# A change to a kernel

A Trainium2 kernel in raw Bass for eight cores. Each change is traced through the code before it is run; then its result is given, and at the end why.

## The inputs

From the reference program:

~~~python
kernel_name = 'mk_sandwich_d1_jaxref_2048_db4f90'
def setup_inputs(seed: int = 0):
    np.random.seed(seed)
    _w = jnp.asarray
    def _L0_attn_setup():
        import jax, jax.numpy as jnp
        import numpy as np
        N_HEADS = 32
        N_KV_HEADS = 8
        ROPE_THETA = 10000.0
        def _rope(x):
            B, S, H, D = x.shape
            inv_freq = 1.0 / ROPE_THETA ** (jnp.arange(0, D, 2, dtype=jnp.float32) / D)
            ang = jnp.arange(S, dtype=jnp.float32)[:, None] * inv_freq[None, :]
            cos = jnp.cos(ang)[None, :, None, :].astype(x.dtype)
            sin = jnp.sin(ang)[None, :, None, :].astype(x.dtype)
            x1 = x[..., 0::2]
            x2 = x[..., 1::2]
            r1 = x1 * cos - x2 * sin
            r2 = x1 * sin + x2 * cos
            return jnp.stack([r1, r2], axis=-1).reshape(B, S, H, D)
        key = jax.random.key(seed)
        ks = jax.random.split(key, 5)
        dim, kv_dim = (2048, 512)
        B, S = (2, 1024)
        s = 0.02
        return {'x': jax.random.normal(ks[0], (B, S, dim), dtype=jnp.float32), 'wq': jax.random.normal(ks[1], (dim, dim), dtype=jnp.float32) * s, 'wk': jax.random.normal(ks[2], (dim, kv_dim), dtype=jnp.float32) * s, 'wv': jax.random.normal(ks[3], (dim, kv_dim), dtype=jnp.float32) * s, 'wo': jax.random.normal(ks[4], (dim, dim), dtype=jnp.float32) * s}
    _L0_attn_in = _L0_attn_setup()
    def _L0_ffn_setup():
        import jax, jax.numpy as jnp
        import numpy as np
        @jax.custom_vjp
        def ste_sign(x):
            return jnp.sign(x)
        def _ste_fwd(x):
            return (jnp.sign(x), None)
        def _ste_bwd(_, g):
            return (g,)
        ste_sign.defvjp(_ste_fwd, _ste_bwd)
        D_MODEL = 2048
        D_HIDDEN = 8192
        key = jax.random.key(seed)
        k_x, k_up, k_dn = jax.random.split(key, 3)
        x = jax.random.normal(k_x, (2, 2048, D_MODEL), dtype=jnp.float32)
        up_weight = jax.random.normal(k_up, (D_HIDDEN, D_MODEL), dtype=jnp.float32) * 0.02
        down_weight = jax.random.normal(k_dn, (D_MODEL, D_HIDDEN), dtype=jnp.float32) * 0.02
        up_scale = jnp.ones((D_HIDDEN,), dtype=jnp.float32)
        down_scale = jnp.ones((D_MODEL,), dtype=jnp.float32)
        output_scale = jnp.ones((1,), dtype=jnp.float32)
        return {'x': x, 'up_weight': up_weight, 'down_weight': down_weight, 'up_scale': up_scale, 'down_scale': down_scale, 'output_scale': output_scale}
    _L0_ffn_in = _L0_ffn_setup()
    _d = {
        "L0_attn_x": _L0_attn_in["x"],
        "L0_attn_wq": _L0_attn_in["wq"],
        "L0_attn_wk": _L0_attn_in["wk"],
        "L0_attn_wv": _L0_attn_in["wv"],
        "L0_attn_wo": _L0_attn_in["wo"],
        "L0_ffn_up_weight": _L0_ffn_in["up_weight"],
        "L0_ffn_down_weight": _L0_ffn_in["down_weight"],
        "L0_ffn_up_scale": _L0_ffn_in["up_scale"],
        "L0_ffn_down_scale": _L0_ffn_in["down_scale"],
        "L0_ffn_output_scale": _L0_ffn_in["output_scale"],
    }
    _x0 = _d["L0_attn_x"]
    _d["L0_attn_x"] = jax.random.normal(jax.random.fold_in(jax.random.key(seed), 1), (2, 4096, 2048), dtype=_x0.dtype)
    del _x0
    return _d
~~~

## The kernel

This version passes the check below. Parts that the changes do not touch are left out, as marked.

~~~python
import numpy as np
from contextlib import ExitStack
import concourse.bass as bass
import concourse.mybir as mybir
from concourse.bass_utils import run_bass_kernel_spmd
F32 = mybir.dt.float32
BF16 = mybir.dt.bfloat16
AF = mybir.ActivationFunctionType
ALU = mybir.AluOpType
ENGINES = ("sync", "gpsimd", "tensor", "vector", "scalar")
KB = 1024
NT = 32
class Prog:
    def __init__(self, nc, block, stack):
        self.nc = nc
        self.block = block
        self.stack = stack
        self.buf = {e: [] for e in ENGINES}
        self.cnt = {}
        self.sems = {}
        self.seen = {e: {} for e in ENGINES}
    def sem(self, name):
        self.sems[name] = self.stack.enter_context(self.nc.semaphore(name))
        self.cnt[name] = 0
    def do(self, eng, fn, sig=None, inc=1):
        if sig is None:
            self.buf[eng].append(("op", fn, None, 0))
            return None
        self.cnt[sig] += inc
        self.buf[eng].append(("op", fn, sig, inc))
        return (sig, self.cnt[sig])
    def wait(self, eng, *toks):
        for tok in toks:
            if tok is None:
                continue
            sig, val = tok
            if val <= 0 or self.seen[eng].get(sig, 0) >= val:
                continue
            self.seen[eng][sig] = val
            self.buf[eng].append(("wait", sig, val))
    def now(self, sig):
        return (sig, self.cnt[sig])
    def v(self, fn):
        return self.do("vector", fn, "v")
    def s(self, fn):
        return self.do("scalar", fn, "s")
    def mm(self, out, lhsT, rhs, start, stop, sig=False):
        return self.do("tensor", lambda e: e.matmul(out, lhsT, rhs, start=start, stop=stop),
                       "t" if sig else None)
    def tr(self, out, in_, ident, sig=False):
        return self.do("tensor", lambda e: e.transpose(out, in_, ident), "t" if sig else None)
    def dma(self, eng, out, in_, sig):
        return self.do(eng, lambda e: e.dma_start(out=out, in_=in_), sig, 16)
    def flush(self):
# ... lines 55 to 70 left out
def build_nc():
    nc = bass.Bass("TRN2", target_bir_lowering=False)
    x = nc.dram_tensor("x", [4096, 2048], F32, kind="ExternalInput")
    wq = nc.dram_tensor("wq", [4 * 128, 8192], F32, kind="ExternalInput")
    wkv = nc.dram_tensor("wkv", [2 * 128, 8192], F32, kind="ExternalInput")
    wo = nc.dram_tensor("wo", [4 * 128, 8192], F32, kind="ExternalInput")
    upw = nc.dram_tensor("upw", [2048, 8192], F32, kind="ExternalInput")
    dnw = nc.dram_tensor("dnw", [2048, 8192], F32, kind="ExternalInput")
    ups = nc.dram_tensor("ups", [128, 64], F32, kind="ExternalInput")
    dns = nc.dram_tensor("dns", [1, 2048], F32, kind="ExternalInput")
    outsc = nc.dram_tensor("outsc", [1, 1], F32, kind="ExternalInput")
    csn = nc.dram_tensor("csn", [4096, 96], F32, kind="ExternalInput")
    ident = nc.dram_tensor("ident", [128, 128], F32, kind="ExternalInput")
    out = nc.dram_tensor("out", [1024, 2048], F32, kind="ExternalOutput")
    xr2sp = nc.dram_tensor("xr2sp", [1024, 2048], F32, kind="Internal")
    xsp = nc.dram_tensor("xsp", [24 * 128, 2048], BF16, kind="Internal")
    base = ((nc.sbuf_base + 63) // 64) * 64
    def at(name, kb, cols, dt, parts=128):
        return nc.alloc_sbuf_tensor_at(name, [parts, cols], dt, offset=base + int(kb * KB))
    stack = ExitStack()
    with stack, nc.Block() as block:
# ... lines 92 to 102 left out
        outs_sb = at("outs_sb", 0.625, 1, F32)
        bst = [at(f"bst{i}", 0.6875 + 0.125 * i, 24, F32) for i in range(2)]
        mv = [at(f"mv{i}", 0.9375 + 0.0625 * i, 8, F32) for i in range(2)]
        cs_own = at("cs_own", 1.0625, 8 * 96, F32)
        Z = 4.125
        KT = at("KT", Z, 4 * 4096, BF16)
        VT = at("VT", Z + 32, 4 * 32 * 192, BF16)
        xnT_own = at("xnT_own", Z + 80, 16 * 1024, BF16)
        aoT = [at(f"aoT{i}", Z + 128 + 16 * i, 16 * 512, BF16) for i in range(2)]
        QT = [[at(f"QT{h}{i}", Z + 160 + 8 * h + 4 * i, 4 * 512, BF16) for i in range(2)] for h in range(2)]
        wstg = [at(f"wstg{i}", Z + kb, 2048, F32) for i, kb in enumerate((184, 68, 160, 168))]
        wkv0 = at("wkv0", Z + 112, 16 * 512, BF16)
        wq0 = [at(f"wq0_{i}", Z + 128 + 16 * i, 16 * 512, BF16) for i in range(2)]
        xb = [at(f"xb{i}", Z + kb, 2048, F32) for i, kb in enumerate((16, 24, 184, 68))]
        xn = [at(f"xn{i}", Z + 176 + 4 * i, 2048, BF16) for i in range(2)]
        xnT_rg = [at(f"xnT_rg{i}", Z + 56 + 4 * i, 2048, BF16) for i in range(3)]
        rpS = [at(f"rpS{i}", Z + 192 + 2 * i, 512, F32) for i in range(2)]
        kS = [at(f"kS{i}", Z + 196 + 0.5 * i, 256, BF16) for i in range(2)]
        qS = [at(f"qS{i}", Z + 197 + i, 512, BF16) for i in range(2)]
        cs_rg = [at(f"cs_rg{i}", Z + 199 + 0.375 * i, 96, F32) for i in range(4)]
        wqA = at("wqA", Z + 112, 16 * 512, BF16)
        W2 = at("W2", Z + 176, 16 * 512, BF16)
        xnT_rl = [at(f"xnT_rl{i}", Z + 136 + 4 * i, 2048, BF16) for i in range(2)]
        rpF = [at(f"rpF{i}", Z + 152 + i, 256, F32) for i in range(2)]
        kvF = at("kvF", Z + 154, 512, F32)
        kqF = at("kqF", Z + 156, 1024, BF16)
        cs_f = [at(f"cs_f{i}", Z + 158 + 0.375 * i, 96, F32) for i in range(4)]
        NE = 4
        ex = [at(f"ex{i}", Z + 192 + 2 * i, 1024, BF16) for i in range(NE)]
        nsA = at("nsA", Z + 200, 512, F32)
        den = at("den", Z + 202, 256, F32)
        wo0 = at("wo0", Z + 80, 16 * 512, BF16)
        xn2T = [at("xn2Ta", Z + 96, 16 * 512, BF16), at("xn2Tb", Z + 32, 16 * 512, BF16)]
        yF = [at(f"yF{i}", Z + 112 + 8 * i, 2048, F32) for i in range(2)]
        xn2F = at("xn2F", Z + 160, 2048, BF16)
# ... lines 138 to 153 left out
        tpP = [ps0.enter_context(nc.psum_tensor(f"tpP{i}", [128, 1024], BF16)) for i in range(2)]
        kvP = [ps0.enter_context(nc.psum_tensor(f"kvP{i}", [128, 512], F32)) for i in range(2)]
        qP = [ps0.enter_context(nc.psum_tensor(f"qP{i}", [128, 512], F32)) for i in range(2)]
        ktP = ps0.enter_context(nc.psum_tensor("ktP", [128, 512], BF16))
        qtP = ps0.enter_context(nc.psum_tensor("qtP", [128, 512], BF16))
        t_eb = p.v(lambda e: e.memset(ebias[:], -20.0))
        t_eps = p.v(lambda e: e.memset(epsb[:], 1e-5))
        t_id = p.dma("gpsimd", id_bf[:], ident[:], "idl")
        t_ones = p.do("gpsimd", lambda e: e.memset(
            bass.AP(VT, 64, [[32 * 768, 128], [192, 64], [1, 64]]), 1.0), "g")
        t_x = [None] * NT
        xb_free = [None] * 4
        def load_x(t):
            if t >= NT:
                return
            p.wait("sync", xb_free[t % 4])
            t_x[t] = p.dma("sync", xb[t % 4][:], x[t * 128:(t + 1) * 128, :], "x%d" % (t % 4))
        def load_w(k):
            return p.dma("sync", wstg[k][:], wkv[0:128, k * 2048:(k + 1) * 2048], "sg%d" % k)
        def cast_w(k, t_l, eng):
            p.wait(eng, t_l)
# ... lines 175 to 186 left out
        t_xn = [None] * NT
# ... lines 188 to 205 left out
        def stats(t):
            if t >= NT:
                return
            b = t % 2
            p.wait("vector", t_x[t], bst_free[b])
            t_st = [p.v(lambda e, k=k: e.bn_stats(bst[b][:, k * 6:k * 6 + 6],
                                                  xb[t % 4][:, k * 512:(k + 1) * 512])) for k in range(4)]
            p.wait("vector", *t_st)
            t_ag[t] = p.v(lambda e: e.bn_aggr(mv[b][:, 0:2], bst[b][:]))
            p.wait("vector", t_ag[t])
            t_ng[t] = p.v(lambda e: e.tensor_scalar(mv[b][:, 5:6], mv[b][:, 0:1], -1.0, None, ALU.mult))
        def norm(t):
            if t >= NT:
                return
            b = t % 2
            ln_rstd(b, t_ag[t], t_ng[t])
            p.wait("scalar", t_x[t], xn_free[b])
            t_xn[t] = p.s(lambda e: e.activation(xn[b][:], xb[t % 4][:], AF.Identity,
                                                 bias=mv[b][:, 4:5], scale=mv[b][:, 3:4]))
            bst_free[b] = t_xn[t]
            xb_free[t % 4] = t_xn[t]
# ... lines 227 to 230 left out
        def turn(t):
            if t >= NT:
                return
            b = t % 2
            own = t < 8
            toks = []
            for h in range(2):
                p.wait("tensor", t_xn[t], tp_free[h], t_id)
                t_tp = None
                for j in range(8):
                    ic = h * 8 + j
                    t_tp = p.tr(tpP[h][:, j * 128:(j + 1) * 128], xn[b][:, ic * 128:(ic + 1) * 128],
                                id_bf[:], sig=(j == 7))
                xn_free[b] = t_tp
                if own:
                    dst = bass.AP(xnT_own, h * 8 * 1024 + t * 128, [[16 * 1024, 128], [1024, 8], [1, 128]])
                else:
                    dst = xnT_rg[t % 3][:, h * 1024:(h + 1) * 1024].rearrange("p (i c) -> p i c", c=128)
                p.wait("scalar", t_tp)
                if not own:
                    p.wait("scalar", rg_free[t % 3], t_xs[t - 3], *t_w0)
                tp_free[h] = p.s(lambda e, h=h, dst=dst: e.copy(
                    dst, tpP[h][:].rearrange("p (i c) -> p i c", c=128)))
                toks.append(tp_free[h])
            t_ev[t] = toks
        def spill(t):
            if 8 <= t < NT:
                p.wait("sync", *t_ev[t])
                t_xs[t] = p.dma("sync", xsp[(t - 8) * 128:(t - 7) * 128, :], xnT_rg[t % 3][:], "xs%d" % (t % 3))
        cs_free = [None] * 4
        rp_free = [None]
        def rope(src, n, cs, cso, dst, dst_free, rp, t_src, t_cs, at_=0):
            row = cs.shape[1]
            h = n // 64
            cosA = bass.AP(cs, cso, [[row, 128], [0, h], [1, 32], [0, 2]])
            sinA = bass.AP(cs, cso + 32, [[row, 128], [0, h], [2, 32], [1, 2]])
            col = src[1]
            swap = bass.AP(src[0], col + 1, [[512, 128], [64, h], [2, 32], [-1, 2]])
            p.wait("vector", t_src, t_cs, rp_free[0])
            p.v(lambda e: e.tensor_tensor(rp[0][:, 0:n].rearrange("p (h f q) -> p h f q", h=h, q=2),
                                          src[0][:, col:col + n].rearrange("p (h f q) -> p h f q", h=h, q=2),
                                          cosA, ALU.mult))
            t_b = p.v(lambda e: e.tensor_tensor(rp[1][:, 0:n].rearrange("p (h f q) -> p h f q", h=h, q=2),
                                                swap, sinA, ALU.mult))
            p.wait("vector", t_b, dst_free)
            rp_free[0] = p.v(lambda e: e.tensor_add(dst[:, at_:at_ + n], rp[0][:, 0:n], rp[1][:, 0:n]))
            return t_b, rp_free[0]
        def flip(src, n, dst, t_src, pool, pool_free):
            p.wait("tensor", t_src, pool_free)
            t_f = None
            for j in range(n // 128):
                t_f = p.tr(pool[:, j * 128:(j + 1) * 128], src[:, j * 128:(j + 1) * 128], id_bf[:],
                           sig=(j == n // 128 - 1))
            p.wait("vector", t_f)
            return t_f, p.v(lambda e: e.tensor_copy(dst, pool[:, 0:n].rearrange("p (j c) -> p j c", c=128)))
        def kt_dst(blk, t):
            return bass.AP(KT, blk * 8192 + t * 128, [[4 * 4096, 128], [4096, 2], [1, 128]])
        def vt_dst(blk, t):
            return bass.AP(VT, blk * 12288 + t * 192, [[32 * 768, 128], [6144, 2], [128, 2], [1, 64]])
        def qt_dst(b, t):
            return bass.AP(QT[t // 4][b % 2], (t % 4) * 128, [[4 * 512, 128], [512, 4], [1, 128]])
        t_kv = [None] * NT
        t_rk = [None] * NT
        kv_free = [[None, None], [None, None]]
        kS_free = [None, None]
# ... lines 296 to 299 left out
        def xnT_of(t, ic):
            if t < 8:
                return xnT_own[:, ic * 1024 + t * 128: ic * 1024 + t * 128 + 128]
            return xnT_rg[t % 3][:, ic * 128:(ic + 1) * 128]
        def kv_mm(t):
            b = t % 2
            p.wait("tensor", *kv_free[b])
            for ic in range(16):
                p.wait("tensor", t_ev[t][ic // 8], t_w0[ic // 4])
                t_kv[t] = p.mm(kvP[b][:], xnT_of(t, ic), wkv0[:, ic * 512:(ic + 1) * 512],
                               ic == 0, ic == 15, sig=(ic == 15))
            rg_free[t % 3] = t_kv[t]
        def kv_out(t):
            b = t % 2
            if t < 8:
                t_b, t_rk[t] = rope((kvP[b], 0), 256, cs_own, t * 96, kS[b], kS_free[b], rpS, t_kv[t], t_cso)
            else:
                t_b, t_rk[t] = rope((kvP[b], 0), 256, cs_rg[t % 4], 0, kS[b], kS_free[b], rpS, t_kv[t], t_csr[t])
                cs_free[t % 4] = t_b
            t_vt[0] = t_vt[1] = p.v(lambda e: e.tensor_copy(
                vt_dst(0, t), kvP[b][:, 256:512].rearrange("p (g a c) -> p g a c", g=2, a=2)))
            kv_free[b] = [t_b, t_vt[0]]
        def load_cs(t):
            if t < 8 or t >= NT:
                return
            p.wait("gpsimd", cs_free[t % 4])
            t_csr[t] = p.dma("gpsimd", cs_rg[t % 4][:], csn[t * 128:(t + 1) * 128, :], "cs%d" % (t % 4))
        def k_flip(t):
            kS_free[t % 2], kt_free[0] = flip(kS[t % 2], 256, kt_dst(0, t), t_rk[t], ktP, kt_free[0])
            t_kt[0] = t_kt[1] = kt_free[0]
        t_q0 = [None] * 16
        t_rq0 = [None] * 16
        q_free = [None, None]
        qS_free = [None, None]
        qt_free = [None]
        t_qt = {}
        def q0_mm(i):
            b, t = i // 8, i % 8
            p.wait("tensor", t_wq0[b], q_free[i % 2])
            for ic in range(16):
                t_q0[i] = p.mm(qP[i % 2][:], xnT_own[:, ic * 1024 + t * 128: ic * 1024 + t * 128 + 128],
                               wq0[b][:, ic * 512:(ic + 1) * 512], ic == 0, ic == 15, sig=(ic == 15))
        def q0_rope(i):
            q_free[i % 2], t_rq0[i] = rope((qP[i % 2], 0), 512, cs_own, (i % 8) * 96, qS[i % 2], qS_free[i % 2],
                                           rpS, t_q0[i], t_cso)
        def q0_flip(i):
            qS_free[i % 2], qt_free[0] = flip(qS[i % 2], 512, qt_dst(i // 8, i % 8), t_rq0[i], qtP, qt_free[0])
            t_qt[i // 8, i % 8] = qt_free[0]
        t_wq0 = [None, None]
        def load_wq0(b, after):
            p.wait("gpsimd", after)
            for k in range(4):
                t_wq0[b] = p.dma("gpsimd", wq0[b][:, k * 2048:(k + 1) * 2048],
                                 wq[b * 128:(b + 1) * 128, k * 2048:(k + 1) * 2048], "wql")
        t_w0 = [None] * 4
        stats(0)
        norm(0)
        turn(0)
        t_w0[0] = xb_free[2] = cast_w(0, l_w[0], "vector")
        load_x(2)
# ... lines 360 to 371 left out
        stats(3)
        qi = q_flipped = 0
        for t in range(NT):
            kv_mm(t)
            norm(t + 3)
            load_x(t + 7)
            turn(t + 2)
            spill(t + 2)
            if t == 1:
                load_wq0(0, t_xn[3])
                for c in range(8, 12):
                    load_cs(c)
            if t >= 1:
                k_flip(t - 1)
            if qi > q_flipped:
                q0_flip(qi - 1)
                q_flipped = qi
            kv_out(t)
            stats(t + 4)
            load_cs(t + 4 if t >= 8 else 0)
            if t == 8:
                load_wq0(1, t_kv[8])
            if t >= 8 and qi < 16 and t % 3 != 2:
                q0_mm(qi)
                q0_rope(qi)
                qi += 1
        k_flip(NT - 1)
        if qi == 16 and (1, 7) not in t_qt:
            q0_flip(15)
        p.wait("gpsimd", p.now("s"), p.now("t"), p.now("xs0"), p.now("xs1"), p.now("xs2"))
        t_ones2 = p.do("gpsimd", lambda e: e.memset(
            bass.AP(VT, 64 * 192 + 64, [[32 * 768, 128], [192, 64], [1, 64]]), 1.0), "g")
        stage1 = (p.now("v"), p.now("s"), p.now("t"))
        p.wait("tensor", *stage1)
        ps0.close()
        ps2 = stack.enter_context(ExitStack())
        sc = [ps2.enter_context(nc.psum_tensor(f"sc{i}", [128, 1024], F32)) for i in range(3)]
        pv = ps2.enter_context(nc.psum_tensor("pv", [128, 512], F32))
        fP = ps2.enter_context(nc.psum_tensor("fP", [128, 512], F32))
# ... lines 411 to 413 left out
        NS = len(steps)
        t_s = [None] * NS
        t_e = [None] * NS
        t_pv = [None] * NS
        pv_free = [None]
        qt_used = {}
        now = [0]
        vec = [0.0]
        def s_mm(s):
            if s >= NS:
                return
            hf, pi, qs, k2 = steps[s]
            pp, j = pi // 4, pi % 4
            if k2 == 0 and qs == 0 and j == 0:
                for t in range(4 * hf, 4 * hf + 4):
                    p.wait("tensor", t_qt[pp, t])
            if s >= 3:
                p.wait("tensor", t_e[s - 3])
                p.wait("tensor", t_kt[pp], t_vt[pp])
            q_ = QT[hf][pp % 2]
            for c in range(2):
                for r in range(2):
                    k0 = pp * 4096 + (2 * k2 + c) * 128
                    t_s[s] = p.mm(sc[s % 3][:, r * 512 + c * 256:r * 512 + c * 256 + 256],
                                  KT[64 * r:64 * r + 64, k0:k0 + 128],
                                  q_[64 * r:64 * r + 64, j * 512 + qs * 256:j * 512 + qs * 256 + 256],
                                  True, True, sig=(c == 1 and r == 1))
            qt_used[hf, pp] = t_s[s]
        def s_exp(s):
            if s >= NS:
                return
            p.wait("scalar", t_s[s], t_eb, t_pv[s - NE] if s >= NE else None)
            t_e[s] = p.s(lambda e: e.activation(ex[s % NE][:], sc[s % 3][:], AF.Exp,
                                                bias=ebias[:], scale=0.125))
        def s_pv(g):
            for s in (g, g + 1):
                hf, pi, qs, k2 = steps[s]
                pp = pi // 4
                p.wait("tensor", t_e[s], t_ones, t_ones2)
                if k2 == 0:
                    p.wait("tensor", pv_free[0])
                for c in range(2):
                    for r in range(2):
                        o = pp * 6144 + (2 * k2 + c) * 192 + 128 * r
                        p.do("tensor", lambda e, s=s, o=o, r=r, c=c, k2=k2: e.matmul(
                            pv[64 * r:64 * r + 64, 0:256], VT[:, o:o + 64],
                            ex[s % NE][:, r * 512 + c * 256:r * 512 + c * 256 + 256],
                            start=k2 == 0 and c == 0, stop=k2 == 15 and c == 1, skip_group_check=True))
            for s in (g, g + 1):
                k2 = steps[s][3]
                for r in range(2):
                    for c in range(2):
                        k = 2 * r + c
                        t_pv[s] = p.do("tensor", lambda e, s=s, r=r, c=c, k=k, k2=k2: e.matmul(
                            pv[32 * k:32 * k + 32, 256:512], VT[:, 64:96],
                            ex[s % NE][:, r * 512 + c * 256:r * 512 + c * 256 + 256],
                            start=False, stop=k2 == 15, skip_group_check=True), "t" if k == 3 else None)
        ns_free = [None]
        t_ao = {}
        def s_norm(s):
            hf, pi, qs, k2 = steps[s]
            p.wait("vector", t_pv[s], ns_free[0])
            t_a = p.v(lambda e: e.tensor_copy(nsA[:], pv[:]))
            pv_free[0] = t_a
            vec_busy(0.8)
            behind.append(s_divide(t_a, hf, pi, qs))
        def s_divide(t_a, hf, pi, qs):
            yield
            p.wait("vector", t_a)
            for k in range(4):
                p.v(lambda e, k=k: e.tensor_copy(den[32 * k:32 * k + 32, :], nsA[32 * (k ^ 1):32 * (k ^ 1) + 32, 256:512]))
            p.wait("vector", p.now("v"))
            t_d = p.v(lambda e: e.tensor_add(den[:], den[:], nsA[:, 256:512]))
            vec_busy(1.8)
# ... lines 488 to 501 left out
        def vec_busy(us):
            vec[0] = max(vec[0], now[0] + 0.3) + us
            return vec[0]
        def until(at_):
            while now[0] < at_ + 0.2:
                yield
        f_free = [None]
        t_wl = {}
        def load_blk(buf, dst, src, row, waits):
            t_wl[buf] = []
            for k in range(4):
                p.wait("gpsimd", *(waits[k] if waits else ()))
                t_wl[buf].append(p.dma("gpsimd", dst[:, k * 2048:(k + 1) * 2048],
                                       src[row * 128:(row + 1) * 128, k * 2048:(k + 1) * 2048],
                                       "%s%d" % (buf, k)))
        kqF_free = [None]
        kvF_free = [None]
        rl_used = [None]
        def out_of_psum(tk):
            p.wait("vector", tk, kvF_free[0])
            f_free[0] = p.v(lambda e: e.tensor_copy(kvF[:], fP[:]))
        def flip8(dst, t_src):
            p.wait("tensor", t_src, f_free[0])
            t_f = None
            for j in range(8):
                t_f = p.tr(fT[:, j * 128:(j + 1) * 128], kqF[:, j * 128:(j + 1) * 128], id_bf[:], sig=(j == 7))
                if j % 4 == 3:
                    yield 1
            kqF_free[0] = t_f
            p.wait("vector", t_f)
            f_free[0] = p.v(lambda e: e.tensor_copy(dst, fT[:, 0:1024].rearrange("p (a j c) -> p a j c", j=4, c=128)))
            yield from until(vec_busy(1.2))
        def q_pair(b, t0, buf, w_sb):
            tk = None
            for i in range(2):
                t = t0 + i
                p.wait("tensor", f_free[0])
                for ic in range(16):
                    p.wait("tensor", t_wl[buf][ic // 4])
                    tk = p.mm(fP[:], xnT_own[:, ic * 1024 + t * 128: ic * 1024 + t * 128 + 128],
                              w_sb[:, ic * 512:(ic + 1) * 512], ic == 0, ic == 15, sig=(ic == 15))
                    yield 1
                out_of_psum(tk)
                at_ = vec_busy(0.8)
                for h in range(2):
                    t_b, t_r = rope((kvF, h * 256), 256, cs_own, t * 96, kqF, kqF_free[0], rpF, f_free[0], t_cso,
                                    i * 512 + h * 256)
                kvF_free[0] = t_b
                vec_busy(2.6)
                yield from until(at_ if i == 0 else vec[0])
            yield from until(256 * (t0 // 4) + 128 * (b - 1))
            p.wait("vector", qt_used[t0 // 4, b - 2])
            yield from flip8(bass.AP(QT[t0 // 4][b % 2], (t0 % 4) * 128, [[4 * 512, 128], [128, 2], [512, 4], [1, 128]]),
                             t_r)
            t_qt[b, t0] = t_qt[b, t0 + 1] = f_free[0]
            q_last[0] = tk
        q_last = [None]
        t_rl = {}
        t_cf = {}
        rl_free = [None, None]
        cf_free = [None] * 4
        def reload(r):
            if r >= 48:
                return
            t = 8 + r % 24
            p.wait("sync", rl_free[r % 2], t_xs[t])
            t_rl[r] = p.dma("sync", xnT_rl[r % 2][:], xsp[(t - 8) * 128:(t - 7) * 128, :], "rl%d" % (r % 2))
            p.wait("sync", cf_free[r % 4])
            t_cf[r] = p.dma("sync", cs_f[r % 4][:], csn[t * 128:(t + 1) * 128, :], "cf%d" % (r % 4))
        def kv_fill(g, order, n_rl):
            pp = 2 + g
            todo = None
            tk = None
            for t0 in order:
                p.wait("tensor", f_free[0])
                for i in range(2):
                    t = t0 + i
                    r = n_rl + i
                    if t >= 8:
                        p.wait("tensor", t_rl[r])
                    for ic in range(16):
                        p.wait("tensor", t_wl["wb"][2 * g + ic // 8])
                        lhs = (xnT_own[:, ic * 1024 + t * 128: ic * 1024 + t * 128 + 128] if t < 8
                               else xnT_rl[r % 2][:, ic * 128:(ic + 1) * 128])
                        w0 = g * 4096 + ic * 256
                        tk = p.do("tensor", lambda e, lhs=lhs, i=i, ic=ic, w0=w0: e.matmul(
                            fP[:, i * 256:(i + 1) * 256], lhs, W2[:, w0:w0 + 256],
                            start=ic == 0 and i == 0, stop=ic == 15, skip_group_check=True),
                            "t" if ic == 15 else None)
                        yield 0.5
                    if t >= 8:
                        rl_free[r % 2] = rl_used[0] = tk
                        if i == 0:
                            reload(r + 2)
                out_of_psum(tk)
                yield from until(vec_busy(0.8))
                if todo is not None:
                    yield from todo()
                    todo = None
                src = bass.AP(kvF, 128, [[512, 128], [256, 2], [64, 2], [1, 64]])
                dst = bass.AP(VT, pp * 6144 + t0 * 192, [[32 * 768, 128], [192, 2], [128, 2], [1, 64]])
                p.wait("vector", p.now("v"))
                t_vt[pp] = p.v(lambda e, src=src, dst=dst: e.tensor_copy(dst, src))
                for i in range(2):
                    t, r = t0 + i, n_rl + i
                    if t < 8:
                        t_b, t_r = rope((kvF, i * 256), 128, cs_own, t * 96, kqF, kqF_free[0], rpF, t_vt[pp], t_cso,
                                        (t % 8) * 128)
                    else:
                        t_b, t_r = rope((kvF, i * 256), 128, cs_f[r % 4], 0, kqF, kqF_free[0], rpF, t_vt[pp], t_cf[r],
                                        (t % 8) * 128)
                        cf_free[r % 4] = t_b
                kvF_free[0] = t_b
                vec_busy(2.4)
                if t0 >= 8:
                    reload(n_rl + 3)
                    n_rl += 2
                if t0 % 8 == 6:
                    def todo(t0=t0, t_r=t_r):
                        yield from flip8(bass.AP(KT, pp * 4096 + (t0 - 6) * 128,
                                                 [[4 * 4096, 128], [512, 2], [128, 4], [1, 128]]), t_r)
                        t_kt[pp] = f_free[0]
            yield from until(vec[0])
            yield from todo()
            kv_last[g] = tk
            kv_done[g] = True
        kv_last = [None, None]
        kv_done = [False, False]
        def q_fill():
            s1 = (p.now("t"), p.now("v"), p.now("s"))
            p.wait("vector", *[p.now("xs%d" % k) for k in range(3)])
            load_blk("wb", W2, wkv, 1, [s1] * 4)
            load_blk("wa", wqA, wq, 2, [s1] * 4)
            p.wait("sync", *s1)
            for r in range(2):
                reload(r)
            yield from until(10)
            yield from kv_fill(0, range(0, 32, 2), 0)
            for t in (0, 2):
                yield from q_pair(2, t, "wa", wqA)
            yield from kv_fill(1, [*range(8, 32, 2), *range(0, 8, 2)], 24)
            load_blk("wb", W2, wq, 3, [(kv_last[0],)] * 2 + [(kv_last[1],)] * 2)
            for t in (0, 2):
                yield from q_pair(3, t, "wb", W2)
            for t in (4, 6):
                yield from q_pair(2, t, "wa", wqA)
            for t in (4, 6):
                yield from q_pair(3, t, "wb", W2)
            wo_free[0] = [(q_last[0],)] * 4
            load_blk("wf", wo0, wo, 0, wo_free[0])
            load_panels(3, "wp3", [q_last[0]])
            t_qdone[0] = p.now("v")
# ... lines 654 to 661 left out
        t_x2T = [None] * 8
        t_n = [None] * 4
        def o_acc(t, q, grab):
            b = t % 2
            for t_ in range(t):
                yield from o_turn(t_)
            p.wait("tensor", f_free[0])
            tk = None
            for ic in range(16):
                while (0, ic) not in t_ao:
                    yield
                p.wait("tensor", t_wl["wf"][ic // 4], t_ao[0, ic])
                tk = p.mm(fP[:], aoT[0][:, ic * 512 + t * 128: ic * 512 + t * 128 + 128],
                          wo0[:, ic * 512:(ic + 1) * 512], ic == 0, ic == 15, sig=(ic == 15 or (grab and ic % 4 == 3)))
# ... lines 676 to 678 left out
            while t >= 2 and t_n[t - 2] is None:
                yield
            p.wait("vector", tk, yF_free[b], bF_free[b], t_sp[t - 2] if t >= 2 else None)
            f_free[0] = p.v(lambda e: e.tensor_copy(yF[b][:, q * 512:(q + 1) * 512], fP[:]))
            at_ = vec_busy(0.8)
            p.wait("vector", f_free[0])
            p.v(lambda e: e.bn_stats(bst[b][:, q * 6:q * 6 + 6], yF[b][:, q * 512:(q + 1) * 512]))
            vec_busy(0.75)
            yield from until(at_)
        def o_scalars(b):
            p.wait("vector", p.now("v"))
            t_ag = p.v(lambda e: e.bn_aggr(mv[b][:, 0:2], bst[b][:]))
            p.wait("vector", t_ag)
# ... lines 692 to 697 left out
        def o_norm(t):
            b = t % 2
            y = yF[b]
            def load_xh(c):
                p.wait("sync", xF_free[0], t_xn[NT - 1], qt_used[0, 3])
                return p.dma("sync", xresF[:], x[t * 128:(t + 1) * 128, c * 1024:(c + 1) * 1024], "x0")
            while t >= 1 and t_n[t - 1] is None:
# ... lines 705 to 727 left out
            while t >= 1 and t_x2T[t - 1] is None:
                yield
            p.wait("vector", xn2F_free[0], qt_used[0, 2])
            t_ = p.v(lambda e: e.tensor_scalar(xn2F[:], y[:], mv[b][:, 3:4], mv[b][:, 4:5], ALU.mult, ALU.add))
            bF_free[b] = t_
# ... lines 733 to 735 left out
        def o_turn(t):
            if t_n[t] is None or t_x2T[t] is not None:
                return
            for h in range(2):
                p.wait("tensor", t_n[t], f_free[0])
                t_tp = None
                for j in range(8):
                    t_tp = p.tr(fT[:, j * 128:(j + 1) * 128], xn2F[:, (h * 8 + j) * 128:(h * 8 + j + 1) * 128],
                                id_bf[:], sig=(j == 7))
                    if j % 4 == 3:
                        yield 1
                xn2F_free[0] = t_tp
                p.wait("vector", t_tp)
                f_free[0] = p.v(lambda e, h=h: e.tensor_copy(
                    bass.AP(xn2T[0], h * 8 * 512 + t * 128, [[16 * 512, 128], [512, 8], [1, 128]]),
                    fT[:, 0:1024].rearrange("p (i c) -> p i c", c=128)))
                yield from until(vec_busy(1.0))
            t_x2T[t] = f_free[0]
        def o_fill():
            for a in (0, 2):
                for q in range(4):
                    if a or q:
                        load_blk("wf", wo0, wo, q, wo_free[0])
                    wo_free[0] = [None] * 4
                    for t in (a, a + 1):
                        yield from o_acc(t, q, t == a + 1)
                        if q == 3:
                            behind.append(o_norm(t))
            load_blk("wf", wo0, wo, 0, wo_free[0])
            load_panels(2, "wp2", [wo_free[0][3][0]])
            for t in (2, 3):
                while t_x2T[t] is None:
                    yield
                    yield from o_turn(t)
            load_panels(1, "wp1", [t_n[2], t_n[3], t_sp[2], t_sp[3]])
        credit = [0.0]
        def step():
            credit[0] = min(credit[0] + (1.13 if now[0] < 3 * NS // 4 else 1.25), 4.0)
            while credit[0] > 0:
                c = next(fill, None)
                if c is None:
                    break
                credit[0] -= c
            for g in list(behind):
                if next(g, 1) == 1:
                    behind.remove(g)
        t_wp = [None] * 4
        def load_panels(q, sig, waits):
            p.wait("gpsimd", *waits)
            for k in range(4):
                t_wp[q] = p.dma("gpsimd", wo_q[q][:, k * 2048:(k + 1) * 2048],
                                wo[q * 128:(q + 1) * 128, k * 2048:(k + 1) * 2048], sig)
        def fills():
            yield from q_fill()
            yield from o_fill()
        def ready(s):
            if s >= NS:
                return True
            hf, pi, qs, k2 = steps[s]
            pp = pi // 4
            return pp < 2 or kv_done[pp - 2] and all((pp, t) in t_qt for t in range(4 * hf, 4 * hf + 4))
        fill = fills()
        for s in range(3):
            s_mm(s)
        s_exp(0)
        s_exp(1)
        for g in range(0, NS, 2):
            now[0] = g
            while not ready(g + 4):
                now[0] += 1
                step()
            s_mm(g + 3)
            s_mm(g + 4)
            s_exp(g + 2)
            s_exp(g + 3)
            s_pv(g)
            if g % 16 == 14:
                s_norm(g + 1)
            step()
            now[0] = g + 1
            step()
        while t_x2T[3] is None or behind:
            now[0] += 1
            step()
        ps2.close()
        ps3 = stack.enter_context(ExitStack())
        woP = [ps3.enter_context(nc.psum_tensor(f"woP{i}", [128, 2048], F32)) for i in range(2)]
        wo_free2 = [t_e[NS - 1], p.now("v")]
        xres_free = [None, None]
        t_xn2 = [None] * 8
# ... lines 826 to 834 left out
        def stage_w(n, k, sl, eng="sync"):
            src, row = (upw, (n // 8) * 4 + n % 8) if n % 8 < 4 else (dnw, (n // 8) * 4 + n % 8 - 4)
            p.wait(eng, stg_free[sl])
            t_ld[n, k] = p.dma(eng, stg[sl][:], src[row * 128:(row + 1) * 128, k * 2048:(k + 1) * 2048],
                               "sg%d" % sl)
        def sign_w(n, k, sl):
            p.wait("scalar", t_ld[n, k], pan_free[n % 2])
            t_sign[n, k] = p.s(lambda e: e.activation(
                pan[n % 2][:, k * 2048:(k + 1) * 2048], stg[sl][:], AF.Sign))
            stg_free[sl] = t_sign[n, k]
        def load_panel(n):
            for k in range(4):
                stage_w(n, k, k)
                sign_w(n, k, k)
        def load_res(t):
            if t >= 8:
                return
            p.wait("sync", xres_free[t % 2])
            t_xr[t] = p.dma("sync", xres[t % 2][:], x[t * 128:(t + 1) * 128, :], "x%d" % (t % 2))
        def wo_mm(t):
# ... lines 855 to 858 left out
            def one(q, ic):
                p.wait("tensor", *(t_wl["wf"] if q == 0 else [t_wp[q]]))
                p.wait("tensor", t_ao[1, ic])
                toks[q] = p.mm(woP[b][:, q * 512:(q + 1) * 512],
# ... lines 863 to 905 left out
        def run(g):
            for _ in g:
                pass
# ... lines 909 to 929 left out
        stage_w(0, 1, 1)
        p.wait("sync", t_x2T[3], xF_free[0])
        load_res(4)
        p.wait("sync", t_ao[1, 15])
# ... lines 934 to 963 left out
        def up(n, hcl, s_):
            U = (n // 8) % 2
# ... lines 966 to 975 left out
            hq = (n // 8) * 16 + hc
            p.wait("vector", tk, t_ups, hid_free[s_])
            t_hid[hc, s_] = p.v(lambda e: e.tensor_scalar(
                hid[s_][:, hc * 512:(hc + 1) * 512], half[U][:, a * 1024 + s_ * 512:a * 1024 + (s_ + 1) * 512],
# ... lines 980 to 1041 left out
        rest = []
        p.wait("tensor", *t_x2T[0:4])
        for hcl in range(4):
            up(0, hcl, 0)
# ... lines 1046 to 1050 left out
        t_outs = p.dma("sync", outs_sb[:], bass.AP(outsc, 0, [[0, 128], [1, 1]]), "c1")
        p.wait("sync", t_x2T[7])
        t_dns = p.dma("sync", sf_sb[:], bass.AP(dns, 0, [[0, 128], [1, 2048]]), "cso")
        for i in range(4):
            acc_free[1, i] = wo_free2[1]
        p.wait("tensor", *t_x2T[4:8])
        for hcl in range(4):
            t_um = up(0, hcl, 1)
        pan_free[0] = t_um
        load_panel(2)
        for qt in range(4):
            U = qt % 2
# ... lines 1063 to 1115 left out
        while rest:
            add_out(*rest.pop(0))
        p.wait("sync", p.now("so"))
        p.flush()
    return nc
def _heads():
    order = []
    for pp in range(4):
        for j in range(4):
            order += [8 * pp + j, 8 * pp + 4 + j]
    return order
# ... lines 1127 to 1139 left out
    def rows(w):
        return np.ascontiguousarray(np.asarray(w).reshape(16, 128, 512).transpose(1, 0, 2)).reshape(128, 8192)
# ... lines 1142 to 1178 left out
~~~

## The check

Each version is built for the chip and then run in the instruction-level simulator with its race detector on. The run must end, and the outputs must be finite and agree with the reference within bounds. A version can fail by a data race, a semaphore race, a deadlock, NaN or inf, wrong values, a read of memory that it has not written, or a refusal by the build. The simulator fills memory that was never written with NaN and refuses most reads of bytes that still belong to an earlier tile.

## Change 1, to the kernel above

~~~diff
--- before.py
+++ after.py
@@ -106,13 +106,14 @@
         cs_own = at("cs_own", 1.0625, 8 * 96, F32)
         Z = 4.125
         KT = at("KT", Z, 4 * 4096, BF16)
-        VT = at("VT", Z + 32, 4 * 32 * 192, BF16)
+        VT = at("VT", Z + 32, 4 * 32 * 128, BF16)
+        ones = at("ones", 4.0625, 32, BF16)
         xnT_own = at("xnT_own", Z + 80, 16 * 1024, BF16)
         aoT = [at(f"aoT{i}", Z + 128 + 16 * i, 16 * 512, BF16) for i in range(2)]
         QT = [[at(f"QT{h}{i}", Z + 160 + 8 * h + 4 * i, 4 * 512, BF16) for i in range(2)] for h in range(2)]
         wstg = [at(f"wstg{i}", Z + kb, 2048, F32) for i, kb in enumerate((184, 68, 160, 168))]
-        wkv0 = at("wkv0", Z + 112, 16 * 512, BF16)
-        wq0 = [at(f"wq0_{i}", Z + 128 + 16 * i, 16 * 512, BF16) for i in range(2)]
+        wkv0 = at("wkv0", Z + 144, 16 * 512, BF16)
+        wq0 = at("wq0", Z + 128, 16 * 512, BF16)
         xb = [at(f"xb{i}", Z + kb, 2048, F32) for i, kb in enumerate((16, 24, 184, 68))]
         xn = [at(f"xn{i}", Z + 176 + 4 * i, 2048, BF16) for i in range(2)]
         xnT_rg = [at(f"xnT_rg{i}", Z + 56 + 4 * i, 2048, BF16) for i in range(3)]
@@ -127,8 +128,8 @@
         kvF = at("kvF", Z + 154, 512, F32)
         kqF = at("kqF", Z + 156, 1024, BF16)
         cs_f = [at(f"cs_f{i}", Z + 158 + 0.375 * i, 96, F32) for i in range(4)]
-        NE = 4
-        ex = [at(f"ex{i}", Z + 192 + 2 * i, 1024, BF16) for i in range(NE)]
+        NE = 8
+        ex = [at(f"ex{i}", Z + (192 if i < 4 else 64) + 2 * i, 1024, BF16) for i in range(NE)]
         nsA = at("nsA", Z + 200, 512, F32)
         den = at("den", Z + 202, 256, F32)
         wo0 = at("wo0", Z + 80, 16 * 512, BF16)
@@ -159,8 +160,7 @@
         t_eb = p.v(lambda e: e.memset(ebias[:], -20.0))
         t_eps = p.v(lambda e: e.memset(epsb[:], 1e-5))
         t_id = p.dma("gpsimd", id_bf[:], ident[:], "idl")
-        t_ones = p.do("gpsimd", lambda e: e.memset(
-            bass.AP(VT, 64, [[32 * 768, 128], [192, 64], [1, 64]]), 1.0), "g")
+        t_ones = p.do("gpsimd", lambda e: e.memset(ones[:], 1.0), "g")
         t_x = [None] * NT
         xb_free = [None] * 4
         def load_x(t):
@@ -286,7 +286,7 @@
         def kt_dst(blk, t):
             return bass.AP(KT, blk * 8192 + t * 128, [[4 * 4096, 128], [4096, 2], [1, 128]])
         def vt_dst(blk, t):
-            return bass.AP(VT, blk * 12288 + t * 192, [[32 * 768, 128], [6144, 2], [128, 2], [1, 64]])
+            return bass.AP(VT, blk * 8192 + t * 128, [[4 * 4096, 128], [4096, 2], [1, 128]])
         def qt_dst(b, t):
             return bass.AP(QT[t // 4][b % 2], (t % 4) * 128, [[4 * 512, 128], [512, 4], [1, 128]])
         t_kv = [None] * NT
@@ -317,7 +317,7 @@
                 t_b, t_rk[t] = rope((kvP[b], 0), 256, cs_rg[t % 4], 0, kS[b], kS_free[b], rpS, t_kv[t], t_csr[t])
                 cs_free[t % 4] = t_b
             t_vt[0] = t_vt[1] = p.v(lambda e: e.tensor_copy(
-                vt_dst(0, t), kvP[b][:, 256:512].rearrange("p (g a c) -> p g a c", g=2, a=2)))
+                vt_dst(0, t), kvP[b][:, 256:512].rearrange("p (g c) -> p g c", g=2)))
             kv_free[b] = [t_b, t_vt[0]]
         def load_cs(t):
             if t < 8 or t >= NT:
@@ -335,22 +335,18 @@
         t_qt = {}
         def q0_mm(i):
             b, t = i // 8, i % 8
-            p.wait("tensor", t_wq0[b], q_free[i % 2])
+            p.wait("tensor", t_wq0[0], q_free[i % 2])
             for ic in range(16):
                 t_q0[i] = p.mm(qP[i % 2][:], xnT_own[:, ic * 1024 + t * 128: ic * 1024 + t * 128 + 128],
-                               wq0[b][:, ic * 512:(ic + 1) * 512], ic == 0, ic == 15, sig=(ic == 15))
+                               wq0[:, ic * 512:(ic + 1) * 512], ic == 0, ic == 15, sig=(ic == 15))
         def q0_rope(i):
             q_free[i % 2], t_rq0[i] = rope((qP[i % 2], 0), 512, cs_own, (i % 8) * 96, qS[i % 2], qS_free[i % 2],
                                            rpS, t_q0[i], t_cso)
         def q0_flip(i):
             qS_free[i % 2], qt_free[0] = flip(qS[i % 2], 512, qt_dst(i // 8, i % 8), t_rq0[i], qtP, qt_free[0])
             t_qt[i // 8, i % 8] = qt_free[0]
-        t_wq0 = [None, None]
-        def load_wq0(b, after):
-            p.wait("gpsimd", after)
-            for k in range(4):
-                t_wq0[b] = p.dma("gpsimd", wq0[b][:, k * 2048:(k + 1) * 2048],
-                                 wq[b * 128:(b + 1) * 128, k * 2048:(k + 1) * 2048], "wql")
+        t_wq0 = [None]
+        t_wl = {"wa": []}
         t_w0 = [None] * 4
         stats(0)
         norm(0)
@@ -378,7 +374,10 @@
             turn(t + 2)
             spill(t + 2)
             if t == 1:
-                load_wq0(0, t_xn[3])
+                p.wait("gpsimd", t_xn[3])
+                for k in range(4):
+                    t_wq0[0] = p.dma("gpsimd", wq0[:, k * 2048:(k + 1) * 2048],
+                                     wq[0:128, k * 2048:(k + 1) * 2048], "wql")
                 for c in range(8, 12):
                     load_cs(c)
             if t >= 1:
@@ -389,18 +388,18 @@
             kv_out(t)
             stats(t + 4)
             load_cs(t + 4 if t >= 8 else 0)
-            if t == 8:
-                load_wq0(1, t_kv[8])
-            if t >= 8 and qi < 16 and t % 3 != 2:
+            if t == 24:
+                p.wait("gpsimd", t_kv[t])
+                for k in range(4):
+                    t_wl["wa"].append(p.dma("gpsimd", wqA[:, k * 2048:(k + 1) * 2048],
+                                            wq[128:256, k * 2048:(k + 1) * 2048], "wa%d" % k))
+            if t >= 8 and t % 3 == 1:
                 q0_mm(qi)
                 q0_rope(qi)
                 qi += 1
         k_flip(NT - 1)
-        if qi == 16 and (1, 7) not in t_qt:
-            q0_flip(15)
-        p.wait("gpsimd", p.now("s"), p.now("t"), p.now("xs0"), p.now("xs1"), p.now("xs2"))
-        t_ones2 = p.do("gpsimd", lambda e: e.memset(
-            bass.AP(VT, 64 * 192 + 64, [[32 * 768, 128], [192, 64], [1, 64]]), 1.0), "g")
+        if q_flipped < 8:
+            q0_flip(7)
         stage1 = (p.now("v"), p.now("s"), p.now("t"))
         p.wait("tensor", *stage1)
         ps0.close()
@@ -449,23 +448,24 @@
             for s in (g, g + 1):
                 hf, pi, qs, k2 = steps[s]
                 pp = pi // 4
-                p.wait("tensor", t_e[s], t_ones, t_ones2)
+                p.wait("tensor", t_e[s], t_ones)
                 if k2 == 0:
                     p.wait("tensor", pv_free[0])
                 for c in range(2):
                     for r in range(2):
-                        o = pp * 6144 + (2 * k2 + c) * 192 + 128 * r
+                        o = pp * 4096 + (2 * k2 + c) * 128 + 64 * r
                         p.do("tensor", lambda e, s=s, o=o, r=r, c=c, k2=k2: e.matmul(
                             pv[64 * r:64 * r + 64, 0:256], VT[:, o:o + 64],
                             ex[s % NE][:, r * 512 + c * 256:r * 512 + c * 256 + 256],
                             start=k2 == 0 and c == 0, stop=k2 == 15 and c == 1, skip_group_check=True))
-            for s in (g, g + 1):
+        def s_sum(g):
+            for s in range(g, g + 4):
                 k2 = steps[s][3]
                 for r in range(2):
                     for c in range(2):
                         k = 2 * r + c
                         t_pv[s] = p.do("tensor", lambda e, s=s, r=r, c=c, k=k, k2=k2: e.matmul(
-                            pv[32 * k:32 * k + 32, 256:512], VT[:, 64:96],
+                            pv[32 * k:32 * k + 32, 256:512], ones[:],
                             ex[s % NE][:, r * 512 + c * 256:r * 512 + c * 256 + 256],
                             start=False, stop=k2 == 15, skip_group_check=True), "t" if k == 3 else None)
         ns_free = [None]
@@ -506,7 +506,6 @@
             while now[0] < at_ + 0.2:
                 yield
         f_free = [None]
-        t_wl = {}
         def load_blk(buf, dst, src, row, waits):
             t_wl[buf] = []
             for k in range(4):
@@ -549,8 +548,9 @@
                 kvF_free[0] = t_b
                 vec_busy(2.6)
                 yield from until(at_ if i == 0 else vec[0])
-            yield from until(256 * (t0 // 4) + 128 * (b - 1))
-            p.wait("vector", qt_used[t0 // 4, b - 2])
+            if b >= 2:
+                yield from until(256 * (t0 // 4) + 128 * (b - 1))
+                p.wait("vector", qt_used[t0 // 4, b - 2])
             yield from flip8(bass.AP(QT[t0 // 4][b % 2], (t0 % 4) * 128, [[4 * 512, 128], [128, 2], [512, 4], [1, 128]]),
                              t_r)
             t_qt[b, t0] = t_qt[b, t0 + 1] = f_free[0]
@@ -598,8 +598,8 @@
                 if todo is not None:
                     yield from todo()
                     todo = None
-                src = bass.AP(kvF, 128, [[512, 128], [256, 2], [64, 2], [1, 64]])
-                dst = bass.AP(VT, pp * 6144 + t0 * 192, [[32 * 768, 128], [192, 2], [128, 2], [1, 64]])
+                src = bass.AP(kvF, 128, [[512, 128], [256, 2], [1, 128]])
+                dst = bass.AP(VT, pp * 4096 + t0 * 128, [[4 * 4096, 128], [128, 2], [1, 128]])
                 p.wait("vector", p.now("v"))
                 t_vt[pp] = p.v(lambda e, src=src, dst=dst: e.tensor_copy(dst, src))
                 for i in range(2):
@@ -624,19 +624,23 @@
             yield from until(vec[0])
             yield from todo()
             kv_last[g] = tk
-            kv_done[g] = True
+            kv_done[g] = 30 in order or g == 1
         kv_last = [None, None]
         kv_done = [False, False]
         def q_fill():
             s1 = (p.now("t"), p.now("v"), p.now("s"))
             p.wait("vector", *[p.now("xs%d" % k) for k in range(3)])
             load_blk("wb", W2, wkv, 1, [s1] * 4)
-            load_blk("wa", wqA, wq, 2, [s1] * 4)
             p.wait("sync", *s1)
             for r in range(2):
                 reload(r)
-            yield from until(10)
-            yield from kv_fill(0, range(0, 32, 2), 0)
+            for t in (0, 2):
+                yield from q_pair(1, t, "wa", wqA)
+            yield from kv_fill(0, range(0, 16, 2), 0)
+            for t in (4, 6):
+                yield from q_pair(1, t, "wa", wqA)
+            load_blk("wa", wqA, wq, 2, [(q_last[0],)] * 4)
+            yield from kv_fill(0, range(16, 32, 2), 8)
             for t in (0, 2):
                 yield from q_pair(2, t, "wa", wqA)
             yield from kv_fill(1, [*range(8, 32, 2), *range(0, 8, 2)], 24)
@@ -769,13 +773,17 @@
                     yield from o_turn(t)
             load_panels(1, "wp1", [t_n[2], t_n[3], t_sp[2], t_sp[3]])
         credit = [0.0]
-        def step():
-            credit[0] = min(credit[0] + (1.13 if now[0] < 3 * NS // 4 else 1.25), 4.0)
+        def filling(least):
+            if credit[0] < least:
+                return
             while credit[0] > 0:
                 c = next(fill, None)
                 if c is None:
                     break
                 credit[0] -= c
+        def step(s, rate):
+            now[0] = s
+            credit[0] = min(credit[0] + rate, 8.0)
             for g in list(behind):
                 if next(g, 1) == 1:
                     behind.remove(g)
@@ -793,30 +801,33 @@
                 return True
             hf, pi, qs, k2 = steps[s]
             pp = pi // 4
-            return pp < 2 or kv_done[pp - 2] and all((pp, t) in t_qt for t in range(4 * hf, 4 * hf + 4))
+            return pp == 0 or (pp < 2 or kv_done[pp - 2]) and all((pp, t) in t_qt for t in range(4 * hf, 4 * hf + 4))
         fill = fills()
         for s in range(3):
             s_mm(s)
         s_exp(0)
         s_exp(1)
         for g in range(0, NS, 2):
-            now[0] = g
+            now[0] = max(now[0], g)
             while not ready(g + 4):
-                now[0] += 1
-                step()
+                step(now[0] + 1, 2.0)
+                filling(0)
             s_mm(g + 3)
             s_mm(g + 4)
             s_exp(g + 2)
             s_exp(g + 3)
             s_pv(g)
+            if g % 4 == 2:
+                s_sum(g - 2)
             if g % 16 == 14:
                 s_norm(g + 1)
-            step()
-            now[0] = g + 1
-            step()
+            rate = 1.42 if g < 5 * NS // 8 else 1.36
+            step(g, rate)
+            step(g + 1, rate)
+            filling(1 if g % 4 == 2 else 5.5)
         while t_x2T[3] is None or behind:
-            now[0] += 1
-            step()
+            step(now[0] + 1, 2.0)
+            filling(0)
         ps2.close()
         ps3 = stack.enter_context(ExitStack())
         woP = [ps3.enter_context(nc.psum_tensor(f"woP{i}", [128, 2048], F32)) for i in range(2)]
~~~

### Trace

**Step 1. The diff, hunk by hunk (KiB from Z).**
- `VT` shrinks to 32 KiB (32..64), tile pitch 128. New `ones`, 64 bytes at 4.0625. `wkv0` moves to 144..160. `wq0` becomes one buffer at 128..144.
- `NE` = 8; `ex4..7` at 72..80.
- The memset goes to `ones`; the VT memsets and `t_ones2` go, with gpsimd's waits on s, t, xs0..2.
- `vt_dst`, its source view, `kv_fill`'s `src`/`dst` and `s_pv`'s `o` take the new pitch.
- Q block 0 alone is made in stage 1 (`t % 3 == 1`). Block 1 uses `q_pair(1, ...)`, with `wqA` loaded at t == 24 on wa0..3.
- The sums move into `s_sum`, four steps at a time.
- `q_pair` skips the reuse wait for b < 2. `kv_fill(0)` is split. `kv_done`, `ready`, `step` and `filling` change.

**Step 2. `ones`.** `cs_own` starts at 1.0625 and holds 8·96·4 = 3072 bytes, so it ends at 4.0625. `ones` takes 32·2 = 64 bytes and ends at 4.125 = Z. The small allocations in the left-out lines are not judged. The gpsimd memset writes every byte; `s_pv` has `p.wait("tensor", t_e[s], t_ones)`, and `s_sum` follows on that engine. A [128,32] stationary operand gives 32 output partitions, matching `pv[32 * k:32 * k + 32, ...]`.

**Step 3. V addressing.** Row length is 4·32·128 = 16384 = 4·4096, the AP's partition step. Stage 1, t = 0: elements 0..127 and 4096..4223. t = 31: 3968..4095 and 8064..8191, pairs 0 and 1. `kv_fill`, pp = 3, t0 = 30: 12288 + 3840, two runs of 128, ending at 16384. The read `pp * 4096 + (2 * k2 + c) * 128 + 64 * r` at k2 = 15, c = 1, r = 1 starts at 4032 in the pair and ends at 4096. Writer and reader agree, and no unwritten gap is read.

**Step 4. New overlaps in VT.** Pair 3 occupies 56..64, under `xnT_rg0/1`. Could its write pass a spill still reading? `q_fill` opens with `p.wait("vector", *[p.now("xs%d" % k) ...])`, and vector had already waited for `t_kv[31]` in `kv_out`. Pair 2 (48..56) lies on no stage 1 buffer printed.

**Step 5. `ex4..7` at 72..80.** `xb3` and `wstg1` cover 68..76. The first writer is `s_exp(4)`, which waits for `t_s[4]`; tensor ran `p.wait("tensor", *stage1)` with v, s and t before it. Tile 31's `stats` and `norm` are inside those counts, and its load was waited for by both. The chain is closed.

**Step 6. `wkv0`, `wq0`, `wqA`.** At 112..128 stage 1 now has no other printed buffer, so the early `wqA` DMA overwrites nothing visible. `wkv0` at 144..160 covers rpF, kvF, kqF, cs_f and also `aoT[1]`. `kvF` is first written after `p.wait("vector", tk, ...)`, where tk is a tensor matmul issued after the last `kv_mm`; the Trainium skill's tensor engine page states that matmuls complete in program order. cs_f is filled on sync after `p.wait("sync", *s1)`. `xnT_rl` over `wq0` has that same wait.

**Step 7. Q block 0 count.** Trips with t ≥ 8 and t % 3 == 1: 10, 13, 16, 19, 22, 25, 28, 31, eight in all. Flips run at 11, 14, ..., 29; after the loop `q_flipped` is 7 and `q0_flip(7)` runs. All `t_qt[0, 0..7]` exist, so `return pp == 0 or` is sound.

**Step 8. Q block 1.** `t_wl["wa"]` holds four tokens of 16 and `q_pair` waits for `[ic // 4]`. The second load of `wqA` waits for `q_last[0]`, the last matmul of `q_pair(1, 6)`, so wa0..3 cannot count further before the first waits are met. The flip's destination, two tiles at 128 and four groups at 512, equals `qt_dst`. `QT[.][1]` is written for the first time, so skipping the reuse wait for b < 2 loses nothing. `ready(128)` demands `t_qt[1, 0..3]`.

**Step 9. Exp ring of eight.** At g, `s_exp(g+2)` needs `t_pv[g-6]` and `s_exp(g+3)` needs `t_pv[g-5]`. For g % 4 == 2 the last sum was at g-4 and covered g-6..g-3. For g % 4 == 0 it was at g-2 and covered g-4..g-1, with the group before complete. Neither token is None. At g = 14, sums cover 12..15 before `s_norm(15)`. The `g % 16 == 14` pattern makes the step count a multiple of 16, so the last group closes too.

**Step 10. Written bits in `pv`.** The PSUM page of the Trainium skill says a first matmul clears the bits of the whole bank in its quadrants. The k2 = 0, c = 0 pair (r = 0, 1) clears all four quadrants after `pv_free`. `s_sum(0)` comes at g = 2, so its k2 = 0 matmul overwrites and later ones add. The next clear, at g = 16, follows the sum at g = 14.

**Step 11. Split `kv_fill(0)`.** First half: t0 = 8, 10, 12, 14 use r = 0..7 and issue reloads through 9. The second half starts at n_rl = 8, t = 16 = 8 + 8, and ends at 24. t0 = 14 and t0 = 30 both satisfy `t0 % 8 == 6`, so `todo` is defined at each end. `kv_done[0]` turns true only with 30 in `order`. Between halves, kqF is protected by `kqF_free[0]` and kvF by `kvF_free[0]`.

**Step 12. Clock and pacing.** Can `max(now[0], g)` let `until` pass too soon? `step(g, ...)` sets `now[0] = s`, so a stall's advance does not persist. A stall at 124 could only wait for `q_pair(1, 0/2)`, which has no `until` on block numbers. Idle yields return None and break `filling`; stalls add 2.0 credit per trip, so the build loop progresses. Work up to the last reload's use costs about 666 units, /1.42 ≈ step 469; formerly 532/1.13 ≈ 471. Thus `xnT_rl` is released about when it was, before aoT[0]'s upper half is due. The guard in `s_divide` is partly left out and not judged.

**Step 13. Removed gpsimd waits.** Its next loads wait for s1 (`W2`); that target does not touch `xnT_rg`, so the lost xs waits protect nothing printed.

**Step 14. Weighing.** No printed line leads to a fault. The riskiest new access is the write of `ex4..7` over `xb3`, closed by `p.wait("tensor", *stage1)` ahead of every `t_s`. What remains is placement in left-out allocations. The forecast is a pass.

Verdict before the run: it passes the check (chance of passing: 84 in 100).

### Result

The version passed the check. It also gave the right result on a Trainium2 chip.

## Why change 1 passed

A near version failed with a data race:

~~~text
RaceCondition: Single-core race (core 0)
WRITE(ex4_105) without proper synchronization with prior op READ(xnT_rg2_78) that updates xs2 to 128, but this WRITE only waited on xs2 >= 112. The prior op is SDMA packets on HWDGE queue of SP (qSPDynamicHW) engines 0,1,2,3,4,5,6,7,8,9,10,11,12,13,14,15 (#57 on engine 0).
Prior Instruction I-275 :  SP DMACopy out=[dt.bfloat16@xsp_set+5505024:[[2048, 128], [1, 2048]]] in=[dt.bfloat16@xnT_rg2_78_set:[[2048, 128], [1, 2048]]] queue=qSPDynamicHW mode=Copy oob_is_err=True cce_op=AluOpType.bypass single_packet=False ant_dge_precooked=True  update:S[xs2]+=16
[cut]
~~~

From that version to this one:

~~~diff
--- before.py
+++ after.py
@@ -130,5 +130,5 @@
         cs_f = [at(f"cs_f{i}", Z + 158 + 0.375 * i, 96, F32) for i in range(4)]
         NE = 8
-        ex = [at(f"ex{i}", Z + (192 if i < 4 else 56) + 2 * i, 1024, BF16) for i in range(NE)]
+        ex = [at(f"ex{i}", Z + (192 if i < 4 else 64) + 2 * i, 1024, BF16) for i in range(NE)]
         nsA = at("nsA", Z + 200, 512, F32)
         den = at("den", Z + 202, 256, F32)
@@ -555,5 +555,5 @@
                              t_r)
             t_qt[b, t0] = t_qt[b, t0 + 1] = f_free[0]
-            q_last[0] = tk; print("q", b, t0, now[0])
+            q_last[0] = tk
         q_last = [None]
         t_rl = {}
@@ -624,5 +624,5 @@
             yield from until(vec[0])
             yield from todo()
-            kv_last[g] = tk; print("kv", g, now[0])
+            kv_last[g] = tk
             kv_done[g] = 30 in order or g == 1
         kv_last = [None, None]
@@ -755,5 +755,5 @@
                     fT[:, 0:1024].rearrange("p (i c) -> p i c", c=128)))
                 yield from until(vec_busy(1.0))
-            t_x2T[t] = f_free[0]; print("x2T", t, now[0])
+            t_x2T[t] = f_free[0]
         def o_fill():
             for a in (0, 2):
@@ -822,5 +822,5 @@
             if g % 16 == 14:
                 s_norm(g + 1)
-            rate = 1.33 if g < 5 * NS // 8 else 1.25
+            rate = 1.42 if g < 5 * NS // 8 else 1.36
             step(g, rate)
             step(g + 1, rate)
~~~

The tight spot is where the four added `ex` buffers land. `ex{i}` sits at `Z + 64 + 2 * i` for i ≥ 4, so they fill 72..80, clear of `xnT_rg2` at 64..68. Of the printed buffers they meet only `xb3` and `wstg1` (68..76), whose last readers are covered by `p.wait("tensor", *stage1)`: `s_exp(4)` waits for `t_s[4]`, which tensor issues after that wait on v, s and t.

stage1 holds no xs count. The near version used base 56, so `ex4` took 64..66 and `ex5` 66..68, on top of `xnT_rg2`. Its last spill is tile 29: (29-8)·128·2048 = 5505024, the offset in the message. Slot 2 spills tiles 8, 11, ..., 29, eight times 16 = 128. The scalar engine's last wait on that slot was `t_xs[t - 3]` in `turn(29)`, tile 26, hence 112. The copy's read of the slot is complete at xs2's full count, which stage1 does not hold.

The rule comes from the message: an engine's write over a DMA's source must be ordered after that DMA's completion. The other printed reuse of these slots, V pair 3 over `xnT_rg0/1`, does wait, in `p.wait("vector", *[p.now("xs%d" % k) for k in range(3)])`. The changed rates do not order these accesses.

The trace in hindsight. The forecast was right. Step 5 decided it, naming the riskiest write and the stage1 chain that closes it; steps 4 and 13 treated the xs counts, though no step set the new `ex` range beside `xnT_rg2`. Step 12 is false in its totals: "about 666 units" and "formerly 532". Recounted, the work is 136 + 264 + 68 + 196 = 664, and formerly 528; divided by the rates, both give about step 467, so its conclusion stands. The pass settles for this build the allocations left open in steps 2 and 14. Step 12 also left the cut guard in `s_divide` open, and the race detector reported nothing there. Step 9's step count rested on the left-out `steps`.

To carry over. When a ring of buffers is enlarged into space freed by an earlier phase, compute each new byte range against every old tenant, and for a tenant read by a DMA find what orders the write after that DMA's completion, such as a wait on its final semaphore count, since engine counters such as stage1 need not include it.
